# A change to a kernel

A Trainium2 kernel in raw Bass. Each change is traced through the code before it is run; then its result is given, and at the end why.

## The inputs

The reference program's inputs, by name, type and shape:

~~~text
L0_attn_x: float32 [8, 1024, 256]
L0_attn_Wq: float32 [256, 256]
L0_attn_Wk: float32 [256, 256]
L0_attn_Wv: float32 [256, 256]
L0_attn_Wo: float32 [256, 256]
L0_attn_Wa: float32 [256, 16]
L0_attn_ba: float32 [16]
L0_attn_Wb: float32 [256, 16]
L0_attn_bb: float32 [16]
L0_attn_Wgd: float32 [256, 128]
L0_attn_Wgu: float32 [128, 256]
L0_attn_rms_w: float32 [16, 16]
L0_attn_qcw: float32 [256, 4]
L0_attn_qcb: float32 [256]
L0_attn_kcw: float32 [256, 4]
L0_attn_kcb: float32 [256]
L0_attn_vcw: float32 [256, 4]
L0_attn_vcb: float32 [256]
L0_ffn_gate_w: float32 [256, 8]
L0_ffn_w1: float32 [8, 256, 512]
L0_ffn_b1: float32 [8, 512]
L0_ffn_ln1_g: float32 [8, 512]
L0_ffn_ln1_b: float32 [8, 512]
L0_ffn_w2: float32 [8, 512, 256]
L0_ffn_b2: float32 [8, 256]
L0_ffn_ln_g: float32 [256]
L0_ffn_ln_b: float32 [256]
~~~

## The kernel

This version passes the check below. Parts that the changes do not touch are left out, as marked.

~~~python
from contextlib import ExitStack
import concourse.bass as bass
from concourse import mybir
F32 = mybir.dt.float32
F16 = mybir.dt.float16
I32 = mybir.dt.int32
ALU = mybir.AluOpType
ACT = mybir.ActivationFunctionType
AX = mybir.AxisListType.X
P = 128
B, T, D = 8, 1024, 256
H, DH = 16, 16
E, HID = 8, 512
TB = 128
NB = T // TB
KC = D // P
MC = HID // P
TAPS = 4
HALO = TAPS - 1
GRP = 3 * KC
HB = B // 2
HT = HB * TB
NG = NB * B
NTOK = NG * P
ROWS = 512
TILES = 2 * NTOK // ROWS + E - 1
SLOTS = TILES * ROWS
XW = D + 1
BIG = 32768.0
RING = 4
FRING = 8
UNITS = 2 * GRP + 2 + 2 + 4
STORED = UNITS - 2
CH = 4
NCH = TB // CH
PAIRS = CH * (CH - 1) // 2
PAIRD = PAIRS + CH
QG = 2
NQ = NCH // QG
POOL_TAPS = 3
QRING = 4
STEPS = 12
Q_UNITS = {49: 1, 50: 2, 53: 3, 58: 4, 61: 5, 62: 6, 64: 7, 66: 8, 68: 9, 70: 10, 71: 11, 76: 12, 80: 13, 82: 14, 83: 15, 84: 16,
     114: 17, 119: 18, 121: 19, 123: 20, 125: 21, 126: 22, 128: 23, 130: 24, 132: 25, 137: 26, 140: 27, 142: 28, 144: 29,
     146: 30, 147: 31, 148: 32}
Q_SCATTER = 44
Q_HALVES = {0: 45, 1: 46, 2: 48, 14: 49, 15: 50, 16: 51, 17: 52, 18: 53, 19: 54, 20: 55, 21: 56, 22: 57, 23: 58, 24: 59, 25: 61, 26:
     62, 27: 64, 40: 65, 41: 66, 42: 67, 43: 68, 44: 69, 45: 71, 46: 72, 47: 73, 48: 74, 49: 75, 50: 76, 51: 77, 52: 78, 53:
     80, 65: 81, 66: 82, 67: 83, 68: 84, 69: 85, 70: 86, 71: 87, 72: 88, 73: 89, 74: 90, 75: 91, 76: 92, 77: 93}
Q_NORM = 113
Q_TILES = {0: 95, 1: 96, 18: 97, 19: 98, 21: 99, 23: 100, 25: 101, 27: 102, 29: 103, 31: 104, 32: 105, 34: 106, 36: 107, 38: 108,
     40: 109, 42: 110, 44: 111, 45: 112, 62: 113}
Q_LAST = {0: 115, 1: 116, 3: 117, 6: 118, 8: 119, 11: 120, 13: 121, 16: 122, 18: 123, 21: 124, 23: 125, 26: 126, 28: 127, 30: 128}
LN_EPS = 1e-5
RMS_EPS = 1e-6
NORM_MIN = 1e-12
MAGIC = float(0x5F3759DF)
def bass_delta_moe(nc, x, wqkv, cw, wab, wgd, wgu, wo, gate, w1, w2, b2, rows, cols, out):
    ctx = ExitStack()
    with ctx:
        def sb(name, shape, dt=F32):
            return ctx.enter_context(nc.sbuf_tensor(name, shape, dt))
        def ps(name, shape, dt=F32):
            return ctx.enter_context(nc.psum_tensor(name, shape, dt))
        def sem(name):
            return ctx.enter_context(nc.semaphore(name))
        def dram(name, shape, dt=F32):
            return nc.dram_tensor(name, shape, dt, kind="Internal").ap()
        qkv_dram = dram("qkv_scratch", (NB, 3, B, H * DH, TB))
        ab_dram = dram("ab_scratch", (NB, 2, B, H, TB))
        o_dram = dram("o_scratch", (NB, B, H * DH, TB))
        gate_dram = dram("gate_scratch", (NB, KC, P, B * TB))
        xn_dram = dram("xn_scratch", (NG, P, D))
        xh_dram = dram("xh_scratch", (NG, P, D))
        xs_dram = dram("xs_scratch", (SLOTS, XW))
        ys_dram = dram("ys_scratch", (SLOTS, D))
        z_dram = dram("z_scratch", (NG, P, D))
        ecol_dram = dram("ecol_scratch", (E, P, 2 * MC))
        b1_dram = dram("b1_scratch", (E, HID))
        brow_dram = dram("brow_scratch", (E, 2, HID + D), F16)
# ... lines 81 to 90 left out
        WPW = KC * TAPS * 3 * D
        wp_flat = sb("wp", [P, 2 * WPW], F16)
# ... lines 93 to 99 left out
        wo_sb = sb("wo_sb", [P, KC, D])
# ... lines 101 to 104 left out
        NCOL = cols.shape[1]
# ... lines 106 to 109 left out
        ECOL = 3 * MC
# ... lines 111 to 116 left out
        x_in = row_flat[:, 0:RING * D].rearrange("p (r d) -> p r d", r=RING)
        xn_row = row_flat[:, RING * D:2 * RING * D].rearrange("p (r d) -> p r d", r=RING)
        rowpair = row_flat[:, :].rearrange("p (r a w) -> p r a w", r=RING, a=2)
        xhl = sb("xhl", [P, RING, 2 * D], F16)
# ... lines 121 to 124 left out
        xT_flat = sb("xT", [P, 2 * 2 * KC * B * (HALO + TB)], F16)
# ... lines 126 to 130 left out
        o_out = sb("o_out", [P, DH, TB])
        prod_q = sb("prod_q", [P, QRING, QG * CH * DH * DH])
        q_flat = prod_q[:, :, :].rearrange("p h x -> p (h x)")
        og_parts = q_flat[:, 0:4 * HT].rearrange("p (n c) -> p n c", n=4)
        og = wp_flat[:, 2 * KC * B * TB:4 * KC * B * TB].bitcast(F32).rearrange("p (k c) -> p k c", k=KC)
        shifted = og_parts[:, 0, :].rearrange("p (g e) -> p g e", e=E)
        expd = og_parts[:, 1, :].rearrange("p (g e) -> p g e", e=E)
        tot = og_parts[:, 2, :].rearrange("p (e g) -> p e g", e=E)
# ... lines 139 to 163 left out
        CSQ = CH * DH * DH
# ... lines 165 to 178 left out
        HG = NG // 4
# ... lines 180 to 185 left out
        XTW = 2 * 2 * KC * ROWS
# ... lines 187 to 197 left out
        act_sb = passing[:, 2 * HID:2 * HID + 2 * MC * 2 * P].rearrange("p (a m t) -> p a m t", a=2, m=MC)
        y_sb = row_flat[:, 0:4 * D].rearrange("p (u c d) -> p u c d", u=2, c=2)
        fstat = sb("fstat", [P, RING, 6])
        s_sb = xT_flat[:, 0:4 * D].bitcast(F32).rearrange("p (a d) -> p a d", a=2)
        oT_v = wp_flat[:, 0:2 * KC * B * TB].bitcast(F32).rearrange("p (g b t) -> p g b t", g=KC, b=B)
        x_ps = ps("x_ps", [P, 2, HT], F16)
        h_ps = ps("h_ps", [P, 2, HT])
# ... lines 205 to 211 left out
        def unit_ps(i):
            return h_ps[:, i, :] if i < 2 else t_ps[:, 2 * (i - 2):2 * (i - 1), :].rearrange("p a b -> p (a b)")
        xtr_ps = x_ps[:, 0, :].rearrange("p (h k t) -> p h k t", h=2, k=KC)
        so_ps = (y_ps[:, 0, :], h_ps[:, 0, 0:D])
# ... lines 216 to 222 left out
        pair_in0 pair_in1 pair_in2 pair_in3 pair_w scat0 scat1 scat2 scat3
        xe_in0 xe_in1 w1_e0 w1_e1 w2_e0 w2_e1 x_tr x_ev wt_done h_full sq_done var_done r_done t_done t_tr g_done y_full y_ev y_out0 y_out1
        fx_in0 fx_in1 fx_in2 fx_in3 fx_in4 fx_in5 fx_in6 fx_in7 ga0 ga1 ga2 ga3 ga4 ga5 ga6 ga7 fsum fneg fctr fsum2 fvar frstd z_norm fmul z_ready z_silu
        z_out0 z_out1 z_out2 z_out3
        og_in oT_in og_done s_full s_free ax_in0 ax_in1 ax_in2 ax_in3 a_mul res_done out0 out1 out2 out3""".split()
        s = {n: sem(n) for n in names}
        def ring(name, n=RING):
            return [s[f"{name}{i}"] for i in range(n)]
        x_in_s, xn_out_s, xh_out_s, stage_out_s = ring("x_in"), ring("xn_out"), ring("xh_out"), ring("stage_out")
        pair_in_s, scat_s, fx_in_s, ga_s = ring("pair_in"), ring("scat"), ring("fx_in", FRING), ring("ga", FRING)
        z_out_s, ax_in_s, out_s = ring("z_out"), ring("ax_in"), ring("out")
        w1_raw_s, w1_out_s = ring("w1_raw", 4), ring("w1_out", 2)
        xe_in_s, w1_e_s, w2_e_s, y_out_s = ring("xe_in", 2), ring("w1_e", 2), ring("w2_e", 2), ring("y_out", 2)
        N_CONST = 10
        N_IN = 9
        N_STORE = NB * STORED
        def stage_index(tau, w):
            return tau * STORED + (w if w < 2 * GRP else w - 2)
# ... lines 241 to 251 left out
        wtap_v = qg[:, :, :, :].rearrange("p n i c -> p (n i c)")[:, 0:3 * D]
        def f_in(g):
            return (x_in, xn_row)[g % FRING // RING][:, g % RING, :]
        block = ctx.enter_context(nc.Block())
        def tile_of(dram_, n):
            tau, b = n // B, n % B
            return dram_[b, tau * TB:(tau + 1) * TB, :]
        @block.sync
        def _(sp):
            sp.dma_start(cols_sb[:, :], cols).then_inc(s["w_in"], 16)
            for n in range(RING):
                sp.dma_start(x_in[:, n, :], tile_of(x, n)).then_inc(x_in_s[n], 16)
            sp.dma_start(taps_b, cw.rearrange("(o k) c -> o k c", o=1).broadcast_to([P, TAPS, 3 * D])).then_inc(s["w_in"], 16)
            sp.dma_start(wqkv_raw, wqkv.rearrange("(k p) c -> p k c", p=P)).then_inc(s["w_in"], 16)
# ... lines 266 to 268 left out
            sp.dma_start(wgu_sb[:, :], wgu).then_inc(s["w_in"], 16)
            sp.dma_start(wo_sb[:, :, :], wo.rearrange("(k p) c -> p k c", p=P)).then_inc(s["w_in"], 16)
            sp.dma_start(rows_sb[:, :, :], rows.rearrange("(o r) d -> o r d", o=1).broadcast_to([P, 2, D])).then_inc(s["w_in"], 16)
            def w1_load(e):
                for k in range(KC):
                    r = (e % 2) * KC + k
                    sp.dma_start(w1_raw[:, r, :], w1[e, k * P:(k + 1) * P, :]).then_inc(w1_raw_s[r], 16)
            def w1_store(e):
                sp.wait_ge(s["w1_split"], e + 1)
                sp.dma_start(w1_dram[e], w1_parts[:, e % 2, :, :, :].rearrange("p h k c -> p (h k c)")).then_inc(w1_out_s[e % 2], 16)
                if e + 2 < E:
                    w1_load(e + 2)
# ... lines 281 to 287 left out
            def row_step(n):
                sl = n % RING
                sp.wait_ge(s["xn_ready"], n + 1)
                if n + RING < NG:
                    sp.dma_start(x_in[:, sl, :], tile_of(x, n + RING)).then_inc(x_in_s[sl], 16)
                sp.dma_start(xn_dram[n], xn_row[:, sl, :]).then_inc(xn_out_s[sl], 16)
                sp.wait_ge(s["xlo_ready"], n + 1)
                sp.dma_start(xh_dram[n], xhl[:, sl, :].bitcast(F32)).then_inc(xh_out_s[sl], 16)
            def unit_store(tau, w):
                if 2 * GRP <= w < 2 * GRP + 2:
# ... lines 298 to 315 left out
            def stage_total(slot, upto):
                n = 0
                for i in range(slot, upto, RING):
                    w = i % STORED
                    n += 32 if 2 * GRP <= w < 2 * GRP + 2 else 16
                return n
            def load_heads(tau):
                for sl in range(RING):
                    sp.wait_ge(stage_out_s[sl], stage_total(sl, tau * STORED + 2 * GRP + 2))
                if tau >= 1:
                    sp.wait_ge(s["heads_free"], tau)
                for src, dst in ((1, 0), (0, 1), (2, 2)):
                    sp.dma_start(kqv[:, dst, :, :].rearrange("p d t -> p (d t)"),
                                 qkv_dram[tau, src].rearrange("b (h d) t -> (b h) (d t)", h=H)).then_inc(s["heads_in"], 16)
                for which, dst in ((0, decay[:, :]), (1, beta[:, :])):
                    sp.dma_start(dst, ab_dram[tau, which].rearrange("b h t -> (b h) t")).then_inc(s["heads_in"], 16)
            def store_o(tau):
                sp.wait_ge(s["o_ready"], tau + 1)
                sp.dma_start(o_dram[tau].rearrange("b (h j) t -> (b h) (j t)", h=H),
                             o_out[:, :, :].rearrange("p j t -> p (j t)")).then_inc(s["o_out"], 16)
# ... lines 336 to 372 left out
            def pair_load(g):
                sl = g % RING
                if g >= RING:
                    sp.wait_ge(scat_s[sl], g // RING * 32)
                for a in range(2):
                    sp.dma_start(rowpair[:, sl, a, 0:D], xh_dram[g]).then_inc(pair_in_s[sl], 16)
# ... lines 379 to 392 left out
            def load_rows(k):
                sl = k % 2
                if k >= 2:
                    sp.wait_ge(s["x_tr"], 2 * (k - 1))
                    sp.wait_ge(s["wt_done"], k - 1)
                sp.dma_start(x_e[:, sl, :, :], xs_dram.rearrange("(k c p) w -> k p c w", c=MC, p=P)[k]).then_inc(xe_in_s[sl], 16)
# ... lines 399 to 414 left out
            def store_y(u):
                sp.wait_ge(s["y_ev"], 2 * u + 2)
                sp.dma_start(ys_view[u], y_sb[:, u % 2, :, :]).then_inc(y_out_s[u % 2], 16)
# ... lines 418 to 439 left out
            def xn_load(g):
                if g >= FRING:
                    sp.wait_ge(s["z_silu"], g - FRING + 1)
                sp.dma_start(f_in(g), xn_dram[g]).then_inc(fx_in_s[g % FRING], 16)
            for r in range(2):
                sp.wait_ge(y_out_s[r], TILES * 16)
            for g in range(FRING):
                xn_load(g)
            for g in range(NG):
                if g == 6:
                    store_o(5)
                if g == 16:
                    load_heads(7)
                if g == 56:
                    store_o(6)
                sp.wait_ge(s["z_silu"], g + 1)
                sp.dma_start(z_dram[g], xhl[:, g % RING, :].bitcast(F32)).then_inc(z_out_s[g % RING], 16)
                if g + FRING < NG:
                    xn_load(g + FRING)
            for sl in range(RING):
                sp.wait_ge(z_out_s[sl], NG // RING * 16)
            def res_load(g):
                sl = g % RING
                if g >= RING:
                    sp.wait_ge(s["res_done"], g - RING + 1)
                sp.dma_start(x_in[:, sl, :], tile_of(x, g)).then_inc(ax_in_s[sl], 16)
                sp.dma_start(xn_row[:, sl, :], z_dram[g]).then_inc(ax_in_s[sl], 16)
            for g in range(RING):
                res_load(g)
            for tau in range(NB):
                if tau > 0:
                    sp.wait_ge(s["s_full"], tau * B)
                sp.dma_start(og[:, :, :], gate_dram[tau].rearrange("g p t -> p g t")).then_inc(s["og_in"], 16)
                if tau == NB - 1:
                    store_o(tau)
                sp.wait_ge(s["o_out"], (tau + 1) * 16)
                if tau > 0:
                    sp.wait_ge(s["og_done"], tau * 2)
                for g in range(KC):
                    sp.dma_start(oT_v[:, g, :, :], o_dram[tau].rearrange("b (g c) t -> g c b t", g=KC)[g]).then_inc(s["oT_in"], 16)
                for b in range(B):
                    n = tau * B + b
                    sp.wait_ge(s["res_done"], n + 1)
                    sp.dma_start(tile_of(out, n), xhl[:, n % RING, :].bitcast(F32)).then_inc(out_s[n % RING], 16)
                    if n + RING < NG:
                        res_load(n + RING)
            for sl in range(RING):
                sp.wait_ge(out_s[sl], NG // RING * 16)
        @block.tensor
        def _(pe):
            def split3(out_, w_hi, w_lo, x_hi, x_lo, n, of):
                parts = ((w_hi, x_hi), (w_hi, x_lo), (w_lo, x_hi))
                for i, (a_, b_) in enumerate(parts):
                    last = nc.tensor.matmul(out_, a_, b_, start=(n == 0 and i == 0), stop=(n == of - 1 and i == 2))
                return last
# ... lines 495 to 498 left out
            def transposes(n):
                sl = n % RING
                pe.wait_ge(s["xlo_ready"], n + 1)
                if n >= 1:
                    pe.wait_ge(s["tr_free"], n)
                for h in range(2):
                    for k in range(KC):
                        last = nc.tensor.transpose(xtr_ps[:, h, k, :], xhl[:, sl, h * D + k * P:h * D + (k + 1) * P], ident16[:, :])
                last.then_inc(s["tr_full"], 1)
            def xpart(tau, h, k, half):
                return xT[:, tau % 2, h, k, half * HB:(half + 1) * HB, HALO:]
            def unit(tau, w):
# ... lines 511 to 532 left out
                else:
                    half, g = (w - 2 * GRP - 4) // 2, w % 2
                    pe.wait_ge(s["gd_ready"], tau * 2 + half + 1)
                    last = nc.tensor.matmul(o_, wgu_sb[:, g * P:(g + 1) * P], gd_sb[:, half, :], start=True, stop=True)
                last.then_inc(s["u_full"], 1)
            nq = [0]
            def queries(upto):
                while nq[0] < upto:
                    q = nq[0]
                    src = prod_q[:, q % QRING, :].rearrange("p (k i x) -> p k i x", k=QG, i=DH)
                    pe.wait_ge(s["pq_full"], QG * (q + 1))
                    if q > 0:
                        pe.wait_ge(s["q_free"], q)
                    for i in range(DH):
                        last = nc.tensor.matmul(q_ps[:, 0:QG * DH * CH].rearrange("p (k x) -> p k x", k=QG), ident[:, :], src[:, :, i, :], start=i == 0, stop=i == DH - 1)
                    last.then_inc(s["q_full"], 1)
                    nq[0] = q + 1
# ... lines 550 to 576 left out
            def rows_in(k, j):
                sl = k % 2
                pe.wait_ge(xe_in_s[sl], 16 * (k // 2 + 1))
                if k == 0 and j == 0:
                    pe.wait_ge(s["tr_free"], NG)
                else:
                    pe.wait_ge(s["x_ev"], 2 * k + j)
                for h in range(2):
                    for c in range(MC):
                        last = nc.tensor.transpose(x_ps[:, h, c * P:(c + 1) * P],
                                                   x_e16[:, sl, c, h * D + j * P:h * D + (j + 1) * P], ident16[:, :])
                last.then_inc(s["x_tr"], 1)
            def hidden(u):
# ... lines 590 to 594 left out
                for c in range(2):
# ... lines 596 to 598 left out
                    for j in range(KC):
                        for i, (h, wh) in enumerate(((0, 0), (0, 1), (1, 0))):
                            nc.tensor.matmul(h_ps[:, c, :], xt_e[:, sl, j, h, r], w1_sb[:, sl, wh, j, :],
                                             start=j == 0 and i == 0, stop=False)
                    nc.tensor.matmul(h_ps[:, c, :], ones16[:, :], brow1[:, sl, :], start=False, stop=True).then_inc(s["h_full"], 1)
            def turn(u):
                if u >= 1:
                    pe.wait_ge(s["g_done"], MC * u)
                for c in range(2):
                    pe.wait_ge(s["t_done"], 2 * u + c + 1)
                    for m in range(MC):
                        last = nc.tensor.transpose(t_ps[:, m, c * P:(c + 1) * P], t_sb[:, c, m * P:(m + 1) * P], ident[:, :])
                        if c == 1:
                            last.then_inc(s["t_tr"], 1)
                        elif m == MC - 1:
                            last.then_inc(s["t_tr"], 1)
            def expert_out(u):
                k = u // 2
# ... lines 617 to 621 left out
                for c in range(2):
                    for m in range(MC):
                        if c == 0:
                            pe.wait_ge(s["g_done"], MC * u + m + 1)
                        nc.tensor.matmul(y_ps[:, c, :], act_sb[:, u % 2, m, c * P:(c + 1) * P], w2_sb[:, sl, m, :],
                                         start=m == 0, stop=False)
                    nc.tensor.matmul(y_ps[:, c, :], ones16[:, :], brow2[:, sl, :], start=False, stop=True).then_inc(s["y_full"], 1)
            queries(Q_SCATTER)
            for j in range(KC):
# ... lines 631 to 641 left out
                    rows_in(u // 2 + 1, 1)
            pe.wait_ge(s["y_ev"], 4 * TILES)
            pe.wait_ge(s["tables_done"], 1)
            queries(Q_NORM)
            for n in range(NG):
                tau, b = n // B, n % B
                if b % HB == 0:
                    pe.wait_ge(s["og_done"], tau * 2 + b // HB + 1)
                if n >= 2:
                    pe.wait_ge(s["s_free"], n - 1)
                for g in range(KC):
                    last = nc.tensor.matmul(so_ps[n % 2], og[:, g, b * P:(b + 1) * P], wo_sb[:, g, :], start=g == 0, stop=g == KC - 1)
                last.then_inc(s["s_full"], 1)
                queries(Q_LAST.get(n, 0))
        @block.scalar
        def _(act):
            A = nc.scalar.activation
            act.wait_ge(s["const_ready"], N_CONST)
            act.wait_ge(s["w_in"], N_IN * 16)
            def stats(n):
                sl = n % RING
                act.wait_ge(x_in_s[sl], (n // RING + 1) * 16)
                if n >= RING:
                    act.wait_ge(s["xn_ready"], n - RING + 1)
                A(junk[:, :], x_in[:, sl, :], ACT.Identity, accum_out=stat[:, sl, 0:1]).then_inc(s["xsum"], 1)
                act.wait_ge(s["xsum"], n + 1)
                A(stat[:, sl, 1:2], stat[:, sl, 0:1], ACT.Copy, scale=-1.0 / D).then_inc(s["xneg"], 1)
                act.wait_ge(s["xneg"], n + 1)
                A(x_in[:, sl, :], x_in[:, sl, :], ACT.Identity, bias=stat[:, sl, 1:2]).then_inc(s["xctr"], 1)
                act.wait_ge(s["xctr"], n + 1)
                A(junk[:, :], x_in[:, sl, :], ACT.Square, accum_out=stat[:, sl, 2:3]).then_inc(s["xsq"], 1)
                act.wait_ge(s["xsq"], n + 1)
                A(stat[:, sl, 3:4], stat[:, sl, 2:3], ACT.Copy, scale=1.0 / D, bias=LN_EPS).then_inc(s["xstat"], 1)
            def norm(n):
                sl = n % RING
                act.wait_ge(s["xpow"], n + 1)
                if n >= RING:
                    act.wait_ge(xn_out_s[sl], n // RING * 16)
                    act.wait_ge(xh_out_s[sl], n // RING * 16)
                    act.wait_ge(s["tr_full"], n - RING + 1)
                A(xn_row[:, sl, :], x_in[:, sl, :], ACT.Copy, scale=stat[:, sl, 4:5]).then_inc(s["xn_ready"], 1)
                act.wait_ge(s["xn_ready"], n + 1)
                A(xhl[:, sl, 0:D], xn_row[:, sl, :], ACT.Copy).then_inc(s["xhi_ready"], 1)
            def columns(n):
                tau, b = n // B, n % B
                act.wait_ge(s["tr_full"], n + 1)
                if tau >= 2 and b == 0:
                    act.wait_ge(s["u_full"], (tau - 1) * UNITS - 4)
                    act.wait_ge(s["halo_done"], tau)
                A(xT[:, tau % 2, :, :, b, HALO:].rearrange("p h k t -> p (h k) t"),
                  xtr_ps[:, :, :, :].rearrange("p h k t -> p (h k) t"), ACT.Copy).then_inc(s["tr_free"], 1)
            def unit(tau, w):
                i = tau * UNITS + w
                o_ = unit_ps(i % 4)
                act.wait_ge(s["u_full"], i + 1)
                if 2 * GRP <= w < 2 * GRP + 2:
                    half = w - 2 * GRP
                    if tau > 0:
                        act.wait_ge(s["u_full"], (tau - 1) * UNITS + 2 * GRP + 4 + 2 * half + 2)
                    ins = A(gd_sb[:, half, :], o_, ACT.Silu)
                    ins.then_inc(s["u_free"], 1)
# ... lines 703 to 714 left out
            def stage_total(slot, upto):
                n = 0
                for i in range(slot, upto, RING):
                    w = i % STORED
                    n += 32 if 2 * GRP <= w < 2 * GRP + 2 else 16
                return n
            nq = [0]
            def takes(upto):
                while nq[0] < upto:
                    q = nq[0]
                    m = q % NQ
                    act.wait_ge(s["q_full"], q + 1)
                    act.wait_ge(s["chain"], STEPS * QG * (q + 1))
                    A(oj[:, m * QG:(m + 1) * QG, :, :].rearrange("p n j c -> p (n j c)"),
                      q_ps[:, 0:QG * DH * CH], ACT.Copy).then_inc(s["q_free"], 1)
                    nq[0] = q + 1
# ... lines 731 to 782 left out
            def gelu(u):
                k = u // 2
                sl = k % 2
                if u % 2 == 0:
                    act.wait_ge(w2_e_s[sl], 48 * (k // 2 + 1))
                if u >= 2:
                    act.wait_ge(s["y_full"], 2 * (u - 1))
                for m in range(MC):
                    act.wait_ge(s["t_tr"], 5 * u + (m // 2) * 2 + 3)
                    A(act_sb[:, u % 2, m, :], t_ps[:, m, :], ACT.Gelu, bias=ecol_sb[:, sl, 1, m:m + 1],
                      scale=ecol_sb[:, sl, 0, m:m + 1]).then_inc(s["g_done"], 1)
            def out_ev(u):
                k, hf = u // 2, u % 2
                if u >= 2:
                    act.wait_ge(y_out_s[u % 2], 16 * (u // 2))
                for c in range(2):
                    act.wait_ge(s["y_full"], 2 * u + 2)
                    A(y_sb[:, u % 2, c, :], y_ps[:, c, :], ACT.Copy, scale=w_slot[:, k % 2, 2 * hf + c:2 * hf + c + 1]).then_inc(s["y_ev"], 1)
            act.wait_ge(s["zero_out"], TILES * 16)
            act.wait_ge(s["brow_out"], 16)
# ... lines 803 to 806 left out
            for sl in range(RING):
                act.wait_ge(stage_out_s[sl], stage_total(sl, NB * STORED))
            takes(Q_SCATTER)
            rows_ev(0, (0, 1))
# ... lines 811 to 821 left out
            def fstats(g):
                sl = g % RING
                st = fstat[:, sl, :]
                act.wait_ge(ga_s[g % FRING], 32 * (g // FRING + 1))
                A(junk[:, :], f_in(g), ACT.Identity, accum_out=st[:, 0:1]).then_inc(s["fsum"], 1)
                act.wait_ge(s["fsum"], g + 1)
                A(st[:, 1:2], st[:, 0:1], ACT.Copy, scale=-1.0 / D).then_inc(s["fneg"], 1)
                act.wait_ge(s["fneg"], g + 1)
                A(f_in(g), f_in(g), ACT.Identity, bias=st[:, 1:2]).then_inc(s["fctr"], 1)
                act.wait_ge(s["fctr"], g + 1)
                A(junk[:, :], f_in(g), ACT.Square, accum_out=st[:, 2:3]).then_inc(s["fsum2"], 1)
                act.wait_ge(s["fsum2"], g + 1)
                A(st[:, 3:4], st[:, 2:3], ACT.Copy, scale=1.0 / D, bias=LN_EPS).then_inc(s["fvar"], 1)
            def fscale(g):
                sl = g % RING
                act.wait_ge(s["frstd"], g + 1)
                A(f_in(g), f_in(g), ACT.Copy, scale=fstat[:, sl, 4:5]).then_inc(s["z_norm"], 1)
            def fsilu(g):
                sl = g % RING
                act.wait_ge(s["z_ready"], g + 1)
                if g >= RING:
                    act.wait_ge(z_out_s[sl], g // RING * 16)
                A(xhl[:, sl, :].bitcast(F32), f_in(g), ACT.Silu).then_inc(s["z_silu"], 1)
            for i in range(NG + 2):
                if i < NG:
                    fstats(i)
                if 1 <= i < NG + 1:
                    fscale(i - 1)
                if i >= 2:
                    fsilu(i - 2)
                takes(Q_TILES.get(i, 0))
            takes(Q_NORM)
            for n in range(NG):
                act.wait_ge(s["s_full"], n + 1)
                if n >= 2:
                    act.wait_ge(s["a_mul"], n - 1)
                A(s_sb[:, n % 2, :], so_ps[n % 2], ACT.Copy).then_inc(s["s_free"], 1)
                takes(Q_LAST.get(n, 0))
        @block.gpsimd
        def _(pool):
            G = nc.gpsimd
# ... lines 863 to 878 left out
            n = 0
            def split(hi, lo, full):
                nonlocal n
                G.tensor_copy(hi, full).then_inc(s["wsplit"], 1)
                pool.wait_ge(s["wsplit"], n + 1)
                G.tensor_tensor(lo, full, hi, ALU.subtract).then_inc(s["wsplit"], 1)
                n += 2
            def halo(tau):
                par = tau % 2
                if tau > 0:
                    pool.wait_ge(s["tr_free"], tau * B)
                if tau >= 2:
                    pool.wait_ge(s["u_full"], (tau - 1) * UNITS - 4)
                G.tensor_copy(xT[:, par, :, :, :, 0:HALO].rearrange("p h k b t -> p (h k b) t"),
                              xT[:, 1 - par, :, :, :, TB:].rearrange("p h k b t -> p (h k b) t")).then_inc(s["halo_done"], 1)
            def rstd_of(n):
                sl = n % RING
                pool.wait_ge(s["xstat"], n + 1)
                G.tensor_tensor(stat[:, sl, 4:5], stat[:, sl, 3:4], minus_half[:, 0:1], ALU.pow).then_inc(s["xpow"], 1)
            def low(n):
                sl = n % RING
                pool.wait_ge(s["xhi_ready"], n + 1)
                G.tensor_tensor(xhl[:, sl, D:2 * D], xn_row[:, sl, :], xhl[:, sl, 0:D], ALU.subtract).then_inc(s["xlo_ready"], 1)
            G.memset(xT[:, 1, :, :, :, TB:], 0.0).then_inc(s["wsplit"], 1)
            n += 1
            pool.wait_ge(s["wsplit"], n)
# ... lines 905 to 965 left out
            for q in range(4 * TILES):
                c = slice(q % 8, q % 8 + 1)
                pool.wait_ge(s["sq_done"], q + 1)
                if q >= 8:
                    pool.wait_ge(s["t_done"], q - 7)
                G.tensor_scalar(svar[:, c], ssq[:, c], 1.0 / HID, LN_EPS, ALU.mult, ALU.add).then_inc(s["var_done"], 1)
                pool.wait_ge(s["var_done"], q + 1)
                G.tensor_tensor(srstd[:, c], svar[:, c], minus_half[:, 0:1], ALU.pow).then_inc(s["r_done"], 1)
            for q in range(2):
                pool.wait_ge(y_out_s[q], TILES * 16)
            def gather(g, a):
                sl = g % FRING
                if a == 0:
                    pool.wait_ge(fx_in_s[sl], 16 * (g // FRING + 1))
                else:
                    pool.wait_ge(ga_s[sl], 32 * (g // FRING) + 16)
                G.indirect_dma_start(f_in(g), None, ys_dram, bass.IndirectOffsetOnAxis(posi[:, a, g:g + 1], 0),
                                     compute_op=ALU.add).then_inc(ga_s[sl], 16)
            def frstd(g):
                sl = g % RING
                pool.wait_ge(s["fvar"], g + 1)
                G.tensor_tensor(fstat[:, sl, 4:5], fstat[:, sl, 3:4], minus_half[:, 0:1], ALU.pow).then_inc(s["frstd"], 1)
            def affine(g):
                sl = g % RING
                pool.wait_ge(s["z_norm"], g + 1)
                G.tensor_tensor(f_in(g), f_in(g), rows_sb[:, 0, :], ALU.mult).then_inc(s["fmul"], 1)
                pool.wait_ge(s["fmul"], g + 1)
                G.tensor_tensor(f_in(g), f_in(g), rows_sb[:, 1, :], ALU.add).then_inc(s["z_ready"], 1)
            for g in range(5):
                gather(g, 0)
            for g in range(4):
                gather(g, 1)
            for i in range(NG + 1):
                if i < NG:
                    frstd(i)
                if i >= 1:
                    affine(i - 1)
                if 4 <= i + 3 < NG:
                    gather(i + 3, 1)
                if 5 <= i + 4 < NG:
                    gather(i + 4, 0)
            for n in range(NG):
                tau, b = n // B, n % B
                sl = n % RING
                if b == 0:
                    pool.wait_ge(s["og_in"], 16 * (tau + 1))
                    pool.wait_ge(s["oT_in"], 32 * (tau + 1))
                    for half in range(2):
                        r = slice(half * HT, (half + 1) * HT)
                        G.tensor_tensor(og[:, :, r], og[:, :, r],
                                        oT_v[:, :, half * HB:(half + 1) * HB, :].rearrange("p g b t -> p g (b t)"), ALU.mult).then_inc(s["og_done"], 1)
                pool.wait_ge(ax_in_s[sl], 32 * (n // RING + 1))
                pool.wait_ge(s["s_free"], n + 1)
                G.tensor_tensor(xn_row[:, sl, :], xn_row[:, sl, :], s_sb[:, n % 2, :], ALU.mult).then_inc(s["a_mul"], 1)
                pool.wait_ge(s["a_mul"], n + 1)
                if n >= RING:
                    pool.wait_ge(out_s[sl], n // RING * 16)
                G.tensor_tensor(xhl[:, sl, :].bitcast(F32), xn_row[:, sl, :], x_in[:, sl, :], ALU.add).then_inc(s["res_done"], 1)
        @block.vector
        def _(dve):
            V = nc.vector
            d = [0]
            def setup(ins):
                ins.then_inc(s["dsetup"], 1)
                d[0] += 1
                dve.wait_ge(s["dsetup"], d[0])
# ... lines 1032 to 1069 left out
            def go(ins):
                ins.then_inc(s["dgate"], 1)
                gn[0] += 1
                dve.wait_ge(s["dgate"], gn[0])
            def last_of(ap, n):
                shape = list(ap.shape) + [n]
                return ap.rearrange("p a (b o) -> p a b o", o=1).broadcast_to(shape) if len(ap.shape) == 3 else \
                    ap.rearrange("p (a o) -> p a o", o=1).broadcast_to(shape)
# ... lines 1078 to 1097 left out
            def flat(ap):
                return ap.rearrange("p a b -> p (a b)")
            def dispatch():
# ... lines 1101 to 1108 left out
                NT = NTOK // ROWS
# ... lines 1110 to 1136 left out
            def pre(ins):
                ins.then_inc(s["prepared"], 1)
                pn[0] += 1
                return pn[0]
            def pre_done(k_):
                dve.wait_ge(s["prepared"], k_)
            def sum_rows(buf, rows_, cols_, out_):
                r = rows_
                while r > 1:
                    r //= 2
                    lo = buf[:, 0:r * cols_]
                    k_ = pre(V.tensor_tensor(out_ if r == 1 else lo, lo, buf[:, r * cols_:2 * r * cols_], ALU.add))
                    pre_done(k_)
            def newton(r_, sq_, x_):
                pre_done(pre(V.tensor_scalar(r_.bitcast(I32), x_.bitcast(I32), -0.5, MAGIC, ALU.mult, ALU.add)))
                for _ in range(3):
                    pre_done(pre(V.scalar_tensor_tensor(out=sq_, in0=r_, scalar=-0.5, in1=r_, op0=ALU.mult, op1=ALU.mult)))
                    pre_done(pre(V.tensor_tensor(sq_, sq_, x_, ALU.mult)))
                    pre_done(pre(V.scalar_tensor_tensor(out=r_, in0=sq_, scalar=1.5, in1=r_, op0=ALU.add, op1=ALU.mult)))
            def bc_mid(ap, n):
                return ap.rearrange("p a (o b) -> p a o b", o=1).broadcast_to([P, ap.shape[1], n, ap.shape[2]])
# ... lines 1158 to 1209 left out
                def over_d(ap):
                    return ap.rearrange("p (o n) c -> p o n c", o=1).broadcast_to([P, DH, NCH, CH])
# ... lines 1212 to 1231 left out
            def step(ins):
                ins.then_inc(s["chain"], 1)
                cn[0] += 1
                return cn[0]
            def chain_done(k_):
                dve.wait_ge(s["chain"], k_)
            HJ = DH // 2
            CJI = [P, HJ, CH, DH]
            JIC = [P, HJ, DH, CH]
            def half(ap, h):
                n_ = ap.shape[-1] // 2
                return ap[:, h * n_:(h + 1) * n_]
# ... lines 1244 to 1250 left out
            def w_prod(n, h):
                chain_done(at_s[h])
                at_w[h] = step(V.tensor_tensor(pw[h], bc_mid(st[h], CH),
                                               wu[:, n, :, 0:DH].rearrange("p (o c) i -> p o c i", o=1).broadcast_to(CJI), ALU.mult))
            def w_sum(n, h):
                chain_done(at_w[h])
                at_v[h] = step(V.tensor_reduce(vh[h], pw[h], AX, ALU.add))
            def u_of(n, h):
                chain_done(at_v[h])
                at_u[h] = step(V.tensor_tensor(uj[:, n, h * HJ:(h + 1) * HJ, :],
                                               wu[:, n, :, DH + h * HJ:DH + (h + 1) * HJ].rearrange("p c j -> p j c"), vh[h], ALU.subtract))
            def ku_prod(n, h):
                chain_done(at_u[h])
                at_o[h] = step(V.tensor_tensor(po[h], kg[:, n, :, :].rearrange("p (o i) c -> p o i c", o=1).broadcast_to(JIC),
                                               bc_mid(uj[:, n, h * HJ:(h + 1) * HJ, :], DH), ALU.mult))
            def ku_sum(n, h):
                chain_done(at_o[h])
                at_d[h] = step(V.tensor_reduce(dl[h], po[h], AX, ALU.add))
            def next_state(n, h):
                chain_done(at_d[h])
                dve.wait_ge(s["pq_full"], at_q[0])
                at_s[h] = step(V.scalar_tensor_tensor(out=st[h], in0=st[h], scalar=gq[:, n, CH - 1:CH], in1=dl[h],
                                                      op0=ALU.mult, op1=ALU.add))
            def q_prod(tau, n):
                c = tau * NCH + n
                g, k = c // QG, c % QG
                chain_done(max(at_s[0], at_s[1]))
                if k == 0 and g >= QRING:
                    dve.wait_ge(s["q_full"], g - QRING + 1)
                dst = prod_q[:, g % QRING, k * CSQ:(k + 1) * CSQ].rearrange("p (i j c) -> p i j c", i=DH, j=DH)
                V.tensor_tensor(dst, last_of(state.rearrange("p j i -> p i j"), CH),
                                qg[:, n, :, :].rearrange("p i (o c) -> p i o c", o=1).broadcast_to([P, DH, DH, CH]),
                                ALU.mult).then_inc(s["pq_full"], 1)
                at_q[0] = c + 1
            def second_half(n, part):
                if part == 0:
                    ku_prod(n, 1)
                elif part == 1:
                    ku_sum(n, 1)
                else:
                    next_state(n, 1)
# ... lines 1292 to 1352 left out
def kernel(**inputs):
# ... lines 1354 to 1358 left out
    def by_partition(v, chunks):
        return v.reshape(chunks, P).T
# ... lines 1361 to 1377 left out
    for name, v in arrays.items():
        v = np.ascontiguousarray(v)
        maps[f"in_{name}"] = v
        args.append(nc.dram_tensor(f"in_{name}", v.shape, mybir.dt.from_np(v.dtype), kind="ExternalInput").ap())
    out = nc.dram_tensor("out_0", f["x"].shape, F32, kind="ExternalOutput").ap()
# ... lines 1383 to 1386 left out
~~~

## The check

Each version is built for the chip and then run in the instruction-level simulator with its race detector on. The run must end, and the outputs must be finite and agree with the reference within bounds. A version can fail by a data race, a semaphore race, a deadlock, NaN or inf, wrong values, a read of memory that it has not written, or a refusal by the build. The simulator fills memory that was never written with NaN and refuses most reads of bytes that still belong to an earlier tile. The race detector takes semaphore waits and drains, with what follows from them, as order. Queue order serves between TensorE's matmuls and transposes, except in the row-tile case below; on another engine it does not order a compute instruction's write after an earlier compute instruction's read, whatever the distance. It also counts as data races, when nothing orders them, two engines on one PSUM bank and 32-partition quadrant, reads included; two matmuls from different row tiles of one tiling mode into one bank and quadrant; and two Pool instructions in which different Q7 cores both read or both write the same 16 partitions, the cores being counted from each operand's start partition. A wait on an engine's compute instruction covers its earlier compute instructions. Most reads of SBUF or PSUM bytes last written under another tensor's name are refused, padding included.

## Change 1, to the kernel above

~~~diff
--- before.py
+++ after.py
@@ -47,10 +47,14 @@
 Q_HALVES = {0: 45, 1: 46, 2: 48, 14: 49, 15: 50, 16: 51, 17: 52, 18: 53, 19: 54, 20: 55, 21: 56, 22: 57, 23: 58, 24: 59, 25: 61, 26:
      62, 27: 64, 40: 65, 41: 66, 42: 67, 43: 68, 44: 69, 45: 71, 46: 72, 47: 73, 48: 74, 49: 75, 50: 76, 51: 77, 52: 78, 53:
      80, 65: 81, 66: 82, 67: 83, 68: 84, 69: 85, 70: 86, 71: 87, 72: 88, 73: 89, 74: 90, 75: 91, 76: 92, 77: 93}
-Q_NORM = 113
-Q_TILES = {0: 95, 1: 96, 18: 97, 19: 98, 21: 99, 23: 100, 25: 101, 27: 102, 29: 103, 31: 104, 32: 105, 34: 106, 36: 107, 38: 108,
-     40: 109, 42: 110, 44: 111, 45: 112, 62: 113}
-Q_LAST = {0: 115, 1: 116, 3: 117, 6: 118, 8: 119, 11: 120, 13: 121, 16: 122, 18: 123, 21: 124, 23: 125, 26: 126, 28: 127, 30: 128}
+Q_LAST = {0: 96, 10: 97, 12: 98, 13: 99, 14: 100, 16: 101, 17: 102, 18: 103, 20: 104, 21: 105, 22: 106, 24: 107, 25: 108, 26: 109,
+     28: 110, 29: 111, 30: 112, 42: 113, 44: 114, 45: 115, 46: 116, 48: 117, 49: 118, 50: 119, 52: 120, 53: 121, 54: 122, 55:
+     128}
+Q_TILES = {1: 96, 13: 97, 15: 98, 16: 99, 17: 100, 19: 101, 20: 102, 21: 103, 23: 104, 24: 105, 25: 106, 27: 107, 28: 108, 29: 109,
+     31: 110, 32: 111, 33: 112, 45: 113, 47: 114, 48: 115, 49: 116, 51: 117, 52: 118, 53: 119, 55: 120, 56: 121, 57: 122, 58:
+     123, 60: 124, 61: 125, 62: 126, 64: 127, 65: 128}
+G_STORE5, G_HEADS7, G_STORE6 = 4, 11, 36
+KEPT = NG - B
 LN_EPS = 1e-5
 RMS_EPS = 1e-6
 NORM_MIN = 1e-12
@@ -74,7 +78,6 @@
         xh_dram = dram("xh_scratch", (NG, P, D))
         xs_dram = dram("xs_scratch", (SLOTS, XW))
         ys_dram = dram("ys_scratch", (SLOTS, D))
-        z_dram = dram("z_scratch", (NG, P, D))
         ecol_dram = dram("ecol_scratch", (E, P, 2 * MC))
         b1_dram = dram("b1_scratch", (E, HID))
         brow_dram = dram("brow_scratch", (E, 2, HID + D), F16)
@@ -132,7 +135,7 @@
         prod_q = sb("prod_q", [P, QRING, QG * CH * DH * DH])
         q_flat = prod_q[:, :, :].rearrange("p h x -> p (h x)")
         og_parts = q_flat[:, 0:4 * HT].rearrange("p (n c) -> p n c", n=4)
-        og = wp_flat[:, 2 * KC * B * TB:4 * KC * B * TB].bitcast(F32).rearrange("p (k c) -> p k c", k=KC)
+        og = wp_flat[:, 2 * KC * B * TB:6 * KC * B * TB].bitcast(F32).rearrange("p (a k c) -> p a k c", a=2, k=KC)
         shifted = og_parts[:, 0, :].rearrange("p (g e) -> p g e", e=E)
         expd = og_parts[:, 1, :].rearrange("p (g e) -> p g e", e=E)
         tot = og_parts[:, 2, :].rearrange("p (e g) -> p e g", e=E)
@@ -198,7 +201,8 @@
         act_sb = passing[:, 2 * HID:2 * HID + 2 * MC * 2 * P].rearrange("p (a m t) -> p a m t", a=2, m=MC)
         y_sb = row_flat[:, 0:4 * D].rearrange("p (u c d) -> p u c d", u=2, c=2)
         fstat = sb("fstat", [P, RING, 6])
-        s_sb = xT_flat[:, 0:4 * D].bitcast(F32).rearrange("p (a d) -> p a d", a=2)
+        last = xT_flat[:, 0:2 * 16 * D].bitcast(F32).rearrange("p (r d) -> p r d", d=D)
+        s_sb, residual, z_kept = last[:, 0:RING, :], last[:, RING:2 * RING, :], last[:, 2 * RING:2 * RING + B, :]
         oT_v = wp_flat[:, 0:2 * KC * B * TB].bitcast(F32).rearrange("p (g b t) -> p g b t", g=KC, b=B)
         x_ps = ps("x_ps", [P, 2, HT], F16)
         h_ps = ps("h_ps", [P, 2, HT])
@@ -223,14 +227,13 @@
         pair_in0 pair_in1 pair_in2 pair_in3 pair_w scat0 scat1 scat2 scat3
         xe_in0 xe_in1 w1_e0 w1_e1 w2_e0 w2_e1 x_tr x_ev wt_done h_full sq_done var_done r_done t_done t_tr g_done y_full y_ev y_out0 y_out1
         fx_in0 fx_in1 fx_in2 fx_in3 fx_in4 fx_in5 fx_in6 fx_in7 ga0 ga1 ga2 ga3 ga4 ga5 ga6 ga7 fsum fneg fctr fsum2 fvar frstd z_norm fmul z_ready z_silu
-        z_out0 z_out1 z_out2 z_out3
-        og_in oT_in og_done s_full s_free ax_in0 ax_in1 ax_in2 ax_in3 a_mul res_done out0 out1 out2 out3""".split()
+        og_in0 og_in1 oT_in og_done s_full s_free ax_in0 ax_in1 ax_in2 ax_in3 a_mul res_done out0 out1 out2 out3""".split()
         s = {n: sem(n) for n in names}
         def ring(name, n=RING):
             return [s[f"{name}{i}"] for i in range(n)]
         x_in_s, xn_out_s, xh_out_s, stage_out_s = ring("x_in"), ring("xn_out"), ring("xh_out"), ring("stage_out")
         pair_in_s, scat_s, fx_in_s, ga_s = ring("pair_in"), ring("scat"), ring("fx_in", FRING), ring("ga", FRING)
-        z_out_s, ax_in_s, out_s = ring("z_out"), ring("ax_in"), ring("out")
+        ax_in_s, out_s = ring("ax_in"), ring("out")
         w1_raw_s, w1_out_s = ring("w1_raw", 4), ring("w1_out", 2)
         xe_in_s, w1_e_s, w2_e_s, y_out_s = ring("xe_in", 2), ring("w1_e", 2), ring("w2_e", 2), ring("y_out", 2)
         N_CONST = 10
@@ -252,6 +255,10 @@
         wtap_v = qg[:, :, :, :].rearrange("p n i c -> p (n i c)")[:, 0:3 * D]
         def f_in(g):
             return (x_in, xn_row)[g % FRING // RING][:, g % RING, :]
+        def z_of(g):
+            return xhl[:, g % RING, :].bitcast(F32) if g < KEPT else z_kept[:, g - KEPT, :]
+        def residual_of(g):
+            return residual[:, g % RING, :] if g < KEPT else f_in(g)
         block = ctx.enter_context(nc.Block())
         def tile_of(dram_, n):
             tau, b = n // B, n % B
@@ -441,48 +448,58 @@
                 if g >= FRING:
                     sp.wait_ge(s["z_silu"], g - FRING + 1)
                 sp.dma_start(f_in(g), xn_dram[g]).then_inc(fx_in_s[g % FRING], 16)
+            def res_load(g):
+                if g < KEPT:
+                    if g >= RING:
+                        sp.wait_ge(s["res_done"], g - RING + 1)
+                    sp.dma_start(residual_of(g), tile_of(x, g)).then_inc(ax_in_s[g % RING], 16)
+                else:
+                    sp.wait_ge(s["z_silu"], g + 1)
+                    sp.dma_start(residual_of(g), tile_of(x, g)).then_inc(fx_in_s[g % FRING], 16)
+            def out_store(g):
+                sp.wait_ge(s["res_done"], g + 1)
+                sp.dma_start(tile_of(out, g), z_of(g)).then_inc(out_s[g % RING], 16)
+            def og_load(tau):
+                if tau >= 2:
+                    sp.wait_ge(s["s_full"], (tau - 1) * B)
+                sp.dma_start(og[:, tau % 2, :, :], gate_dram[tau].rearrange("g p t -> p g t")).then_inc(s[f"og_in{tau % 2}"], 16)
+            def oT_load(tau):
+                sp.wait_ge(s["o_out"], (tau + 1) * 16)
+                sp.wait_ge(s["og_done"], tau * 2)
+                for g in range(KC):
+                    sp.dma_start(oT_v[:, g, :, :], o_dram[tau].rearrange("b (g c) t -> g c b t", g=KC)[g]).then_inc(s["oT_in"], 16)
             for r in range(2):
                 sp.wait_ge(y_out_s[r], TILES * 16)
             for g in range(FRING):
                 xn_load(g)
+            oT_load(0)
+            og_load(0)
+            for g in range(RING):
+                res_load(g)
+            og_load(1)
             for g in range(NG):
-                if g == 6:
-                    store_o(5)
-                if g == 16:
-                    load_heads(7)
-                if g == 56:
-                    store_o(6)
-                sp.wait_ge(s["z_silu"], g + 1)
-                sp.dma_start(z_dram[g], xhl[:, g % RING, :].bitcast(F32)).then_inc(z_out_s[g % RING], 16)
                 if g + FRING < NG:
                     xn_load(g + FRING)
-            for sl in range(RING):
-                sp.wait_ge(z_out_s[sl], NG // RING * 16)
-            def res_load(g):
-                sl = g % RING
-                if g >= RING:
-                    sp.wait_ge(s["res_done"], g - RING + 1)
-                sp.dma_start(x_in[:, sl, :], tile_of(x, g)).then_inc(ax_in_s[sl], 16)
-                sp.dma_start(xn_row[:, sl, :], z_dram[g]).then_inc(ax_in_s[sl], 16)
-            for g in range(RING):
-                res_load(g)
-            for tau in range(NB):
-                if tau > 0:
-                    sp.wait_ge(s["s_full"], tau * B)
-                sp.dma_start(og[:, :, :], gate_dram[tau].rearrange("g p t -> p g t")).then_inc(s["og_in"], 16)
-                if tau == NB - 1:
-                    store_o(tau)
-                sp.wait_ge(s["o_out"], (tau + 1) * 16)
-                if tau > 0:
-                    sp.wait_ge(s["og_done"], tau * 2)
-                for g in range(KC):
-                    sp.dma_start(oT_v[:, g, :, :], o_dram[tau].rearrange("b (g c) t -> g c b t", g=KC)[g]).then_inc(s["oT_in"], 16)
-                for b in range(B):
-                    n = tau * B + b
-                    sp.wait_ge(s["res_done"], n + 1)
-                    sp.dma_start(tile_of(out, n), xhl[:, n % RING, :].bitcast(F32)).then_inc(out_s[n % RING], 16)
-                    if n + RING < NG:
-                        res_load(n + RING)
+                if 3 <= g < KEPT + 3:
+                    out_store(g - 3)
+                    if g + 1 < KEPT:
+                        res_load(g + 1)
+                if g % B == HB and g // B + 1 < NB - 1:
+                    oT_load(g // B + 1)
+                if g % B == 2 and 2 <= g // B + 1 < NB:
+                    og_load(g // B + 1)
+                if g == G_STORE5:
+                    store_o(5)
+                if g == G_HEADS7:
+                    load_heads(7)
+                if g == G_STORE6:
+                    store_o(6)
+                if g >= KEPT:
+                    res_load(g)
+            store_o(NB - 1)
+            oT_load(NB - 1)
+            for g in range(KEPT, NG):
+                out_store(g)
             for sl in range(RING):
                 sp.wait_ge(out_s[sl], NG // RING * 16)
         @block.tensor
@@ -642,7 +659,6 @@
                     rows_in(u // 2 + 1, 1)
             pe.wait_ge(s["y_ev"], 4 * TILES)
             pe.wait_ge(s["tables_done"], 1)
-            queries(Q_NORM)
             for n in range(NG):
                 tau, b = n // B, n % B
                 if b % HB == 0:
@@ -650,7 +666,7 @@
                 if n >= 2:
                     pe.wait_ge(s["s_free"], n - 1)
                 for g in range(KC):
-                    last = nc.tensor.matmul(so_ps[n % 2], og[:, g, b * P:(b + 1) * P], wo_sb[:, g, :], start=g == 0, stop=g == KC - 1)
+                    last = nc.tensor.matmul(so_ps[n % 2], og[:, tau % 2, g, b * P:(b + 1) * P], wo_sb[:, g, :], start=g == 0, stop=g == KC - 1)
                 last.then_inc(s["s_full"], 1)
                 queries(Q_LAST.get(n, 0))
         @block.scalar
@@ -837,11 +853,15 @@
                 act.wait_ge(s["frstd"], g + 1)
                 A(f_in(g), f_in(g), ACT.Copy, scale=fstat[:, sl, 4:5]).then_inc(s["z_norm"], 1)
             def fsilu(g):
-                sl = g % RING
                 act.wait_ge(s["z_ready"], g + 1)
-                if g >= RING:
-                    act.wait_ge(z_out_s[sl], g // RING * 16)
-                A(xhl[:, sl, :].bitcast(F32), f_in(g), ACT.Silu).then_inc(s["z_silu"], 1)
+                if RING <= g < KEPT:
+                    act.wait_ge(out_s[g % RING], g // RING * 16)
+                A(z_of(g), f_in(g), ACT.Silu).then_inc(s["z_silu"], 1)
+            def attention_ev(n):
+                act.wait_ge(s["s_full"], n + 1)
+                if n >= RING:
+                    act.wait_ge(s["a_mul"], n - RING + 1)
+                A(s_sb[:, n % RING, :], so_ps[n % 2], ACT.Copy).then_inc(s["s_free"], 1)
             for i in range(NG + 2):
                 if i < NG:
                     fstats(i)
@@ -849,14 +869,12 @@
                     fscale(i - 1)
                 if i >= 2:
                     fsilu(i - 2)
+                if 3 <= i < KEPT + 3:
+                    attention_ev(i - 3)
                 takes(Q_TILES.get(i, 0))
-            takes(Q_NORM)
-            for n in range(NG):
-                act.wait_ge(s["s_full"], n + 1)
-                if n >= 2:
-                    act.wait_ge(s["a_mul"], n - 1)
-                A(s_sb[:, n % 2, :], so_ps[n % 2], ACT.Copy).then_inc(s["s_free"], 1)
-                takes(Q_LAST.get(n, 0))
+            takes(NB * NQ)
+            for n in range(KEPT, NG):
+                attention_ev(n)
         @block.gpsimd
         def _(pool):
             G = nc.gpsimd
@@ -991,36 +1009,45 @@
                 G.tensor_tensor(f_in(g), f_in(g), rows_sb[:, 0, :], ALU.mult).then_inc(s["fmul"], 1)
                 pool.wait_ge(s["fmul"], g + 1)
                 G.tensor_tensor(f_in(g), f_in(g), rows_sb[:, 1, :], ALU.add).then_inc(s["z_ready"], 1)
+            def gated(tau, half):
+                pool.wait_ge(s[f"og_in{tau % 2}"], 16 * (tau // 2 + 1))
+                pool.wait_ge(s["oT_in"], 32 * (tau + 1))
+                r = slice(half * HT, (half + 1) * HT)
+                G.tensor_tensor(og[:, tau % 2, :, r], og[:, tau % 2, :, r],
+                                oT_v[:, :, half * HB:(half + 1) * HB, :].rearrange("p g b t -> p g (b t)"), ALU.mult).then_inc(s["og_done"], 1)
+            def product(n):
+                pool.wait_ge(s["z_silu"], n + 1)
+                pool.wait_ge(s["s_free"], n + 1)
+                G.tensor_tensor(z_of(n), z_of(n), s_sb[:, n % RING, :], ALU.mult).then_inc(s["a_mul"], 1)
+                pool.wait_ge(s["a_mul"], n + 1)
+                if n < KEPT:
+                    pool.wait_ge(ax_in_s[n % RING], 16 * (n // RING + 1))
+                else:
+                    pool.wait_ge(fx_in_s[n % FRING], 16 * (NG // FRING + 1))
+                G.tensor_tensor(z_of(n), z_of(n), residual_of(n), ALU.add).then_inc(s["res_done"], 1)
             for g in range(5):
                 gather(g, 0)
             for g in range(4):
                 gather(g, 1)
+            for half in range(2):
+                gated(0, half)
             for i in range(NG + 1):
                 if i < NG:
                     frstd(i)
+                if 4 <= i + 3 < NG:
+                    gather(i + 3, 1)
                 if i >= 1:
                     affine(i - 1)
-                if 4 <= i + 3 < NG:
-                    gather(i + 3, 1)
                 if 5 <= i + 4 < NG:
                     gather(i + 4, 0)
-            for n in range(NG):
-                tau, b = n // B, n % B
-                sl = n % RING
-                if b == 0:
-                    pool.wait_ge(s["og_in"], 16 * (tau + 1))
-                    pool.wait_ge(s["oT_in"], 32 * (tau + 1))
-                    for half in range(2):
-                        r = slice(half * HT, (half + 1) * HT)
-                        G.tensor_tensor(og[:, :, r], og[:, :, r],
-                                        oT_v[:, :, half * HB:(half + 1) * HB, :].rearrange("p g b t -> p g (b t)"), ALU.mult).then_inc(s["og_done"], 1)
-                pool.wait_ge(ax_in_s[sl], 32 * (n // RING + 1))
-                pool.wait_ge(s["s_free"], n + 1)
-                G.tensor_tensor(xn_row[:, sl, :], xn_row[:, sl, :], s_sb[:, n % 2, :], ALU.mult).then_inc(s["a_mul"], 1)
-                pool.wait_ge(s["a_mul"], n + 1)
-                if n >= RING:
-                    pool.wait_ge(out_s[sl], n // RING * 16)
-                G.tensor_tensor(xhl[:, sl, :].bitcast(F32), xn_row[:, sl, :], x_in[:, sl, :], ALU.add).then_inc(s["res_done"], 1)
+                if i % HB == HB - 1 and B <= i + 1 < KEPT:
+                    gated((i + 1) // B, (i + 1) // HB % 2)
+                if 4 <= i < KEPT + 4:
+                    product(i - 4)
+            for half in range(2):
+                gated(NB - 1, half)
+            for n in range(KEPT, NG):
+                product(n)
         @block.vector
         def _(dve):
             V = nc.vector
~~~

### Trace

1. The hunks in order.
- Constants: `Q_NORM` goes. `Q_LAST` and `Q_TILES` are renumbered, and `G_STORE5, G_HEADS7, G_STORE6 = 4, 11, 36` and `KEPT = 56` are new.
- `z_dram` goes.
- `og` becomes two buffers in `wp_flat`.
- `s_sb` grows to 4 rows; `residual` (4 rows) and `z_kept` (8 rows) join it in `xT_flat`.
- Semaphores: `z_out*` go and `og_in` splits in two. `z_of` and `residual_of` are added.
- SP: norm and attention loops merge, with `res_load`, `out_store`, `og_load`, `oT_load`.
- PE: `queries(Q_NORM)` goes and `og` is indexed by `tau % 2`.
- ACT: `attention_ev(i-3)` joins the norm loop.
- Pool: `gated` and `product(i-4)` join the norm loop, and the second gather moves before `affine`.

2. Sizes. `KC*B*TB` = 2048. `oT_v` takes fp16 elements 0..4095 of `wp_flat`, `og[0]` 4096..8191, `og[1]` 8192..12287. `WPW` = 2·4·3·256 = 6144, so `wp` holds 12288: an exact fit. `xT` holds 2·2·2·8·131 = 8384 elements and `last` takes 8192, giving 16 fp32 rows: 4 + 4 + 8. No SBUF tensor grows, and the semaphore count falls by three. The outer name `last` is consumed at once, and the engine functions assign their own `last`.

3. Are earlier users of those bytes finished? SP loads `og` and `residual` after `sp.wait_ge(y_out_s[r], TILES * 16)`. Those stores follow every `y_ev`, which follows all expert matmuls. ACT writes `s_sb` after `s_full`, whose PE instruction follows the expert reads. The lines that place other views (93 to 99, 187 to 197, prepare) are left out, so an unseen later user of the newly taken bytes cannot be judged.

4. Is `gate_dram` complete when `og_load(0)` and `og_load(1)` run early? ACT waits on `stage_out_s` for `NB * STORED` before its expert work, and SP's `y_out` wait follows from that. This orders all gate stores.

5. `og` reuse. `og_load(2)` at g=10 waits `s_full` >= 8, so tiles 0..7 have been read from buffer 0. `og_load(7)` at g=50 waits 48, so tiles 40..47 of tau 5 are read from buffer 1. `og_in0` sees loads 0,2,4,6 and `gated` waits 16·(tau//2+1); only one load per semaphore is in flight. PE n=16 waits `og_done` >= 5, which is `gated(2, 0)`. Closed.

6. `oT_v` reuse. `oT_load(1)` at g=4 waits `og_done` >= 2, and `oT_load(2)` at g=12 waits 4, given by `gated(1,1)` at Pool i=11. `oT_load(6)` at g=44 waits `o_out` >= 112, and `store_o(6)` was issued at g=36. `oT_load(5)` at g=36 waits 96, with `store_o(5)` issued at g=4. The last, `oT_load(7)`, waits 128 after `store_o(7)` and `og_done` >= 14, from i=51. `oT_in` advances by 32 per load and each load follows the previous reads.

7. Does `gated` in the Pool loop deadlock? At i=7, `gated(1,0)` needs SP g=4, which needs `out_store(1)`, so `res_done` >= 2, from `product(1)` at i=5. At i=15, `gated(2,0)` needs SP g=12, which needs `product(9)` at i=13. At i=47, `gated(6,0)` needs SP g=44, so `product(41)` at i=45. All lie earlier.

8. The general ring at ACT iteration j. `fstats(j)` needs `gather(j,1)` at Pool j-3. `fsilu(j-2)` needs `affine(j-2)` at Pool j-1 and the store of j-6, issued at SP g=j-3 after `product(j-6)` at Pool j-2. That product needs `attention_ev(j-6)` at ACT j-3. SP g=j-3 also needs `z_silu` >= j-2, given at ACT j-1. `attention_ev(j-3)` needs `a_mul` >= j-6, from `product(j-7)` at Pool j-3. `gather(i+4,0)` at Pool i needs SP g=i-4, where `xn_load(i+4)` stands; SP g=i-5 needs `product(i-8)` at Pool i-4. No cycle.

9. `xhl` slot for g<56: `fsilu(g)` waits `out_s[g%4]` >= 16·(g//4). For g=52 that is 208, thirteen stores (0..48), and store 52 has not been issued yet. Stores 52 and 56 may overlap, but the only remaining wait is the final 256, the full total. Closed.

10. Residual. For g<56, slot g%4 is reloaded after `res_done` >= g-3, so tile g-4 is read. For g>=56, `res_load` waits `z_silu` >= g+1 and writes `f_in(g)`, which `fsilu(g)` has finished reading. `fx_in_s` then stands at 9·16 = 144, exactly the wait `16 * (NG // FRING + 1)`. The gather's wait of 128 comes before the residual increment because of that `z_silu`. Closed.

11. `product` on Pool: the multiply waits for `z_silu` and `s_free`, and the in-place add waits for `a_mul`. All operands are fp32 in SBUF, so GpSimd never touches PSUM. All start at partition 0. `s_sb` slots are rewritten only after `a_mul` >= n-3.

12. Moving `gather(i+3,1)` before `affine(i-1)`: the slots (i+3)%8 and (i-1)%8 differ, and the gather still waits `ga_s` for its first half.

13. PSUM: `so_ps` alternates between `y_ps` and `h_ps`. PE n waits `s_free` >= n-1, so the slot's last read is over. PE n=0 follows `y_ev` = 4·TILES. `q_ps` reads already ran beside these matmuls under the old `Q_LAST`, and the banks do not change.

14. Query schedule. PE after n=0 goes to 96 and ACT takes 96 at i=1; PE n=0 needs `gated(0,0)`, which precedes Pool's loop and needs only `oT_load(0)` and `og_load(0)`. Each later PE entry n pairs with ACT i=n+3: 10/13 gives 97, 30/33 gives 112, 42/45 gives 113, 54/57 gives 122. `attention_ev(n)` precedes `takes` in that iteration, and `s_full` precedes the queries. PE n=55 runs to 128 while ACT i=58..65 takes 123..128 with no further attention tile, since `attention_ev(55)` is at i=58. `range(NG + 2)` reaches 65.

15. SP blocks at `store_o(6)`, g=36, until `o_ready` 7. ACT i=33 takes 112 and needs SP only to g=30. `store_o(5)` at g=4 needs query 96, taken at ACT i=1. `load_heads(7)` at g=11 needs `heads_free` 7. Its increment is in prepare or chunk, left out. ACT reaches 97 at i=13 needing only SP g=10, so the wait is safe if the buffers are freed by the time block 6's first queries exist. No printed line contradicts this.

16. Tail: SP `res_load(63)` needs ACT i=65. Then `store_o(7)`, `oT_load(7)`, Pool `gated(7,*)`, PE n=56.., ACT `attention_ev(56..63)`, `product` and `out_store` follow in line. `z_kept` has one slot per tile.

17. No fault is found in the printed lines. The riskiest new access is the SP load of `og[1]` and of `residual` into bytes of earlier phases, closed by the `y_out_s` wait. The remaining doubt is unseen aliases and the `heads_free` point. The forecast is a pass.

Verdict before the run: it passes the check (chance of passing: 82 in 100).

### Result

The version passed the check. It also gave the right result on a Trainium2 chip.

## Why change 1 passed

A near version failed with a semaphore race:

~~~text
SemaphoreRace: Pool (I-21202) waits for semaphore $228 og_in >= 16, which can be met by SP (I-2734) (incremented it to 16) and also by SP (I-2739) (incremented it to 32): on hardware the wait may pass after either.
~~~

From that version to this one (the hunks that bear on the fault; one other is left out):

~~~diff
--- before.py
+++ after.py
@@ -227,5 +228,5 @@
         xe_in0 xe_in1 w1_e0 w1_e1 w2_e0 w2_e1 x_tr x_ev wt_done h_full sq_done var_done r_done t_done t_tr g_done y_full y_ev y_out0 y_out1
         fx_in0 fx_in1 fx_in2 fx_in3 fx_in4 fx_in5 fx_in6 fx_in7 ga0 ga1 ga2 ga3 ga4 ga5 ga6 ga7 fsum fneg fctr fsum2 fvar frstd z_norm fmul z_ready z_silu
-        og_in oT_in og_done s_full s_free ax_in0 ax_in1 ax_in2 ax_in3 a_mul res_done out0 out1 out2 out3""".split()
+        og_in0 og_in1 oT_in og_done s_full s_free ax_in0 ax_in1 ax_in2 ax_in3 a_mul res_done out0 out1 out2 out3""".split()
         s = {n: sem(n) for n in names}
         def ring(name, n=RING):
@@ -462,5 +463,5 @@
                 if tau >= 2:
                     sp.wait_ge(s["s_full"], (tau - 1) * B)
-                sp.dma_start(og[:, tau % 2, :, :], gate_dram[tau].rearrange("g p t -> p g t")).then_inc(s["og_in"], 16)
+                sp.dma_start(og[:, tau % 2, :, :], gate_dram[tau].rearrange("g p t -> p g t")).then_inc(s[f"og_in{tau % 2}"], 16)
             def oT_load(tau):
                 sp.wait_ge(s["o_out"], (tau + 1) * 16)
@@ -1010,5 +1011,5 @@
                 G.tensor_tensor(f_in(g), f_in(g), rows_sb[:, 1, :], ALU.add).then_inc(s["z_ready"], 1)
             def gated(tau, half):
-                pool.wait_ge(s["og_in"], 16 * (tau + 1))
+                pool.wait_ge(s[f"og_in{tau % 2}"], 16 * (tau // 2 + 1))
                 pool.wait_ge(s["oT_in"], 32 * (tau + 1))
                 r = slice(half * HT, (half + 1) * HT)
~~~

The likeliest break was the new double buffering of `og`. SP calls `og_load(0)`, four `res_load` calls and `og_load(1)`; none of those after the first waits, since `res_load` waits only for `g >= RING` and `og_load` only for `tau >= 2`. Both gate loads can be in flight together.

In the near version both raised `og_in`, and Pool's `gated(0, 0)` waited for 16. The message names that wait (I-21202) and two increments, SP I-2734 to 16 and I-2739 to 32. Their distance of five fits load, four `res_load`, load. The DMA page states the rule: a DMA's 16 arrives as separate engine increments, so two DMAs in flight on one semaphore can fill the count before the first has landed. Pool could then multiply unloaded bytes of `og`.

Here each parity has its own semaphore, `s[f"og_in{tau % 2}"]`, with the wait `16 * (tau // 2 + 1)`. Load 2 first waits `s_full` >= 8, and tile 0 needs `gated(0, 0)`, which waited for load 0. So one semaphore never has two loads in flight. The one hunk left out between the two versions stands before the semaphore names, as the line numbers show, so it holds neither the gate loads nor this wait.

The trace in hindsight. Step 5 decided it: "only one load per semaphore is in flight". Recounted, `og_in0` takes loads 0, 2, 4, 6 with waits 16 to 64, and each reload waits `s_full` >= 8(tau-1). Step 17 ranked another access as riskiest and never said that loads 0 and 1 overlap, which is why the split matters. Step 3 (aliases) and step 15 (`heads_free`) rested on left-out lines, and the pass in the simulator and the right chip result settle both for this version. Step 13 closed its `q_ps` point partly on the earlier schedule.

To carry over. When a change double-buffers a DMA target and issues both first loads without a wait between them, check that each in-flight slot has its own semaphore and that the waits count loads per slot.
